# A change to a kernel

A Trainium2 kernel in raw Bass. Each change is traced through the code before it is run; then its result is given, and at the end why.

## The inputs

From the reference program:

~~~python
kernel_name = 'mk_conv_attn_hybrid_d2_conv_nchw384_r4_2e5aeb'
~~~

The reference program's inputs, by name, type and shape:

~~~text
x: float32 [32, 96, 32, 32]
L0_conv_qkv_w: float32 [96, 288]
L0_conv_proj_w: float32 [96, 96]
L0_conv_proj_b: float32 [96]
L0_conv_ln_g: float32 [96]
L0_conv_ln_b: float32 [96]
L0_conv_fc1_w: float32 [96, 384]
L0_conv_fc1_b: float32 [384]
L0_conv_fc2_w: float32 [384, 96]
L0_conv_fc2_b: float32 [96]
L1_attn_Wk: float32 [96, 96]
L1_attn_Wq: float32 [96, 96]
L1_attn_Wv: float32 [96, 96]
L1_attn_Wp: float32 [96, 96]
L1_attn_bp: float32 [96]
L1_ffn_W1: float32 [384, 96]
L1_ffn_b1: float32 [384]
L1_ffn_W2: float32 [96, 384]
L1_ffn_b2: float32 [96]
~~~

## The kernel

This version passes the check below. Parts that the changes do not touch are left out, as marked.

~~~python
import concourse.bass as bass
from concourse import mybir
from contextlib import ExitStack
import math
FP32 = mybir.dt.float32
BF16 = mybir.dt.bfloat16
U32 = mybir.dt.uint32
ALU = mybir.AluOpType
ACT = mybir.ActivationFunctionType
AX = mybir.AxisListType
BATCH, C, SIDE = 32, 96, 32
L = SIDE * SIDE
P = 128
TILES = L // P
BANK = 512
# ... lines 16 to 19 left out
HEADS, HD = 6, C // 6
ROWS = L * C // HD
NHEADS = BATCH * HEADS
PW = 3 * HD // 2
PACK = PW + HD + PW
STACK = 6 * HD
# ... lines 26 to 28 left out
NEG = -1.0e30
def _bcast(ap, axis, n):
    ap = ap.unsqueeze(axis)
    shape = list(ap.shape)
    shape[axis] = n
    return ap.broadcast_to(shape)
def _above(sem_wait, sem, value):
    if not isinstance(value, int) or value > 0:
        sem_wait(sem, value)
def _constants(nc, ctx):
    def sb(name, shape, dt=FP32):
        return ctx.enter_context(nc.sbuf_tensor(name, shape, dt))
    w = {}
    w["ident"] = sb("ident", [P, P])
    w["ident_bf"] = sb("ident_bf", [P, P], BF16)
    w["mask_queries"] = sb("mask_queries", [P, P], BF16)
# ... lines 45 to 62 left out
def prepare(nc, w, A):
    ctx = ExitStack()
    with ctx:
        def sb(name, shape, dt=FP32):
            return ctx.enter_context(nc.sbuf_tensor(name, shape, dt))
        def sem(name):
            return ctx.enter_context(nc.semaphore(name))
# ... lines 70 to 95 left out
        bank = [ctx.enter_context(nc.psum_tensor(f"prep{i}", [P, BANK], FP32)) for i in range(8)]
# ... lines 97 to 121 left out
        with nc.Block() as block:
# ... lines 123 to 129 left out
            def _(pool):
# ... lines 131 to 134 left out
                link(pool.affine_select(out=w["ident"][:, :], in_=w["ident"][:, :], compare_op=ALU.not_equal,
                                        fill=1.0, base=0, pattern=[[-1, P]], channel_multiplier=1), 2)
                link(pool.memset(w["ident_bf"][:, :], 0.0), 3)
                link(pool.affine_select(out=w["ident_bf"][:, :], in_=w["ident_bf"][:, :], compare_op=ALU.not_equal,
                                        fill=1.0, base=0, pattern=[[-1, P]], channel_multiplier=1), 4)
                link(pool.memset(w["mask_queries"][:, :], 0.0), 5)
                link(pool.affine_select(out=w["mask_queries"][:, :], in_=w["mask_queries"][:, :],
                                        compare_op=ALU.is_ge, fill=NEG, base=0, pattern=[[-1, P]],
                                        channel_multiplier=1), 6)
                n = 6
                for name, size, value in (("group_mean", GN_CH, 1.0 / GN_CH),
# ... lines 146 to 148 left out
                    link(pool.affine_select(out=v, in_=v, compare_op=ALU.is_ge, fill=0.0, base=0,
                                            pattern=[[-size, C // size], [0, size]], channel_multiplier=1), n + 2)
                    link(pool.affine_select(out=v, in_=v, compare_op=ALU.is_ge, fill=0.0, base=size - 1,
                                            pattern=[[size, C // size], [0, size]], channel_multiplier=-1), n + 3)
                    n += 3
                link(pool.memset(w["centre"][:, :], -1.0 / C), n + 1)
                link(pool.affine_select(out=w["centre"][:, :], in_=w["centre"][:, :], compare_op=ALU.not_equal,
                                        fill=1.0 - 1.0 / C, base=0, pattern=[[-1, C]], channel_multiplier=1), n + 2)
# ... lines 157 to 205 left out
            def _(pe):
# ... lines 207 to 218 left out
                for k in range(CHUNKS):
                    mm = pe.transpose(bank[7][:, k * C:(k + 1) * C], w2_raw[:, k * P:(k + 1) * P], idn[0:C, 0:C])
# ... lines 221 to 227 left out
def _pipeline(eng, body, items, stages, unroll, ahead=0):
    first = -(-(stages + 2) // unroll) * unroll
    count = (items - ahead - first) // unroll
    last = first + count * unroll
    def peeled(i):
        body(i, i % unroll, i // unroll, lambda s: 0 <= i - s < items)
    for i in range(-ahead, first):
        peeled(i)
    with eng.Fori(0, count) as k:
        for r in range(unroll):
            body(k * unroll + (first + r), r, k + first // unroll, lambda s: True)
    for i in range(last, items + stages - 1):
        peeled(i)
def _dmas(lap, slot, back, slots):
    return (lap + ((slot - back) // slots + 1)) * 16
def conv_block(nc, w, x_in, x1, rows):
    with ExitStack() as ctx:
        def sb(name, shape, dt=FP32):
            return ctx.enter_context(nc.sbuf_tensor("cb_" + name, shape, dt))
        def sem(name):
            return ctx.enter_context(nc.semaphore("cb_" + name))
        X = sb("x", [C, 2, L])
        XR = sb("x_again", [C, 2, L])
        X1 = sb("x1", [C, 2, L])
        XS = sb("xs", [C, 2, L])
# ... lines 253 to 256 left out
        QKV = sb("qkv", [P, 2, TILES, 4 * C])
# ... lines 258 to 264 left out
        KH = sb("k_hat", [P, 2, TILES, C])
        XN = sb("xn", [P, 2, TILES, C])
# ... lines 267 to 272 left out
        OH = sb("o_hat", [P, TILES, C])
        AM = sb("attn_matrix", [C, C])
        MM = sb("query_matrix", [C, C])
        XNT = sb("xn_t", [C, L])
        OHT = sb("o_hat_t", [C, L])
# ... lines 278 to 288 left out
        pq, pt, pf, po = (ctx.enter_context(nc.psum_tensor("cb_ps_" + n, [P, 2 * BANK], FP32))
                          for n in ("qkv", "turn", "hidden", "out"))
        KV, M_, G_ = po[0:C, 0:C], po[0:C, C:2 * C], po[0:C, 2 * C:2 * C + 3]
# ... lines 292 to 300 left out
        S = {n: sem(n) for n in names}
        def halves(ps):
            return ps[:, :].rearrange("p (a n) -> p a n", a=2)[:, :, 0:4 * C]
        with nc.Block() as block:
            @block.sync
            def _(sp):
                def body(i, r, lap, on):
# ... lines 308 to 326 left out
            def _(dve):
                def body(i, r, lap, on):
# ... lines 329 to 365 left out
                    if on(1):
                        dve.wait_ge(S["squares"], 2 * i)
                        dve.tensor_reduce(VS[:, :], SQ[:, :, 2 * C:3 * C], AX.X, ALU.add)
                        dve.tensor_reduce(NS[:, :, :],
                                          SQ[:, :, 0:2 * C].rearrange("p t (h d) -> p t h d", d=LIN_DIM),
                                          AX.X, ALU.add).then_inc(S["norm_sums"], 1)
# ... lines 372 to 375 left out
                        dve.tensor_tensor(XN[:, q, :, :], QKV[:, q, :, 3 * C:4 * C], _bcast(XRS[:, :], 2, C),
                                          ALU.mult).then_inc(S["xn_ready"], 1)
                        dve.tensor_tensor(KH[:, q, :, :].rearrange("p t (h d) -> p t h d", d=LIN_DIM),
                                          QKV[:, q, :, C:2 * C].rearrange("p t (h d) -> p t h d", d=LIN_DIM),
                                          _bcast(KR[:, :, :], 3, LIN_DIM), ALU.mult).then_inc(S["khat_ready"], 1)
                    if on(-1):
                        dve.wait_ge(x_loaded[q], _dmas(lap, r, -1, 2))
                        for a in range(2):
                            dve.bn_stats(STATS[:, a, :], X[:, q, a * BANK:(a + 1) * BANK]).then_inc(S["bn_parts"], 1)
                        dve.wait_ge(S["bn_parts"], 2 * i + 4)
                        _above(dve.wait_ge, S["g_done"], i + 1)
                    if on(3):
                        dve.wait_ge(S["out_done"], i - 2)
                        dve.wait_ge(xr_loaded[q], _dmas(lap, r, 3, 2))
                        _above(dve.wait_ge, x1_stored[q], _dmas(lap, r, 5, 2))
                        _above(dve.wait_ge, S["a_psum"], TILES * (i - 4))
                        dve.scalar_tensor_tensor(out=X1[:, q, :], in0=po[0:C, :], scalar=w["out_bias"][:, 0:1],
                                                 in1=XR[:, q, :], op0=ALU.add, op1=ALU.add).then_inc(S["x1_ready"], 1)
                    if on(-1):
                        dve.bn_aggr(MV[:, 0:2], STATS[:, :, :]).then_inc(S["bn_done"], 1)
                        dve.wait_ge(S["bn_done"], i + 2)
                        dve.scalar_tensor_tensor(out=MV[:, 2:3], in0=MV[:, 0:1], scalar=MV[:, 0:1], in1=MV[:, 1:2],
                                                 op0=ALU.mult, op1=ALU.add).then_inc(S["mv_ready"], 1)
                    if on(2):
                        dve.wait_ge(S["u_done"], i - 1)
                        dve.wait_ge(S["qv_ready"], i - 1)
                        _above(dve.wait_ge, S["ohat_ready"], i - 2)
# ... lines 403 to 406 left out
                    if on(0):
# ... lines 408 to 410 left out
                        _above(dve.wait_ge, S["u_done"], i - 1)
                        dve.tensor_scalar(XS[:, r, :], X[:, r, :], GS[:, 0:1], GV[:, 2:3], ALU.subtract,
                                          ALU.mult).then_inc(S["xs_ready"], 1)
                _pipeline(dve, body, BATCH, 7, 2, ahead=1)
            @block.gpsimd
            def _(pool):
                def body(i, r, lap, on):
                    q = (r + 1) % 2
                    if on(3):
                        pool.wait_ge(S["o_scale"], i - 2)
                        _above(pool.wait_ge, S["oht_psum"], i - 3)
                        pool.tensor_tensor(OH[:, :, :].rearrange("p t (h d) -> p (t h) d", d=LIN_DIM),
                                           O[:, :, :].rearrange("p t (h d) -> p (t h) d", d=LIN_DIM),
                                           _bcast(OI[:, :], 2, LIN_DIM), ALU.mult).then_inc(S["ohat_ready"], 1)
                    if on(5):
                        pool.wait_ge(S["a_scale"], i - 4)
                        _above(pool.wait_ge, rows_stored[q], _dmas(lap, r, 7, 2))
                        v = PK[:, q, :, PW:PW + HD].bitcast(FP32).rearrange("p (t j) d -> p t j d", j=HEADS)
                        pool.tensor_tensor(v, AQKV[:, q, :, 2 * C:3 * C].rearrange("p t (j d) -> p t j d", d=HD),
                                           _bcast(_bcast(ASC[:, q, :], 2, HEADS), 3, HD),
                                           ALU.mult).then_inc(S["v_ready"], 1)
                        pool.wait_ge(S["high_ready"], i - 4)
                        _above(pool.wait_ge, S["low_ready"], i - 5)
                        pool.tensor_tensor(AR1[:, :, :, :], AQK[:, :, :, :], part(q, 0),
                                           ALU.subtract).then_inc(S["rest_ready"], 1)
                    if on(1):
                        pool.wait_ge(S["norm_roots"], 2 * i)
                        pool.tensor_tensor(QV[:, q, :, :].rearrange("p t (h d) -> p t h d", d=LIN_DIM),
                                           QKV[:, q, :, 2 * C:3 * C].rearrange("p t (h d) -> p t h d", d=LIN_DIM),
                                           _bcast(NR[:, q, :, 0:8], 3, LIN_DIM), ALU.mult).then_inc(S["qv_ready"], 1)
                    if on(5):
                        pool.tensor_tensor(part(q, 1), AQK[:, :, :, :], part(q, 0),
                                           ALU.subtract).then_inc(S["mid_ready"], 1)
                _pipeline(pool, body, BATCH, 7, 2)
            @block.scalar
            def _(act):
                def body(i, r, lap, on):
# ... lines 448 to 451 left out
                    if on(2):
                        act.wait_ge(S["xnt_psum"], i - 1)
                        act.activation(XNT[:, :], pt[0:C, :], ACT.Copy).then_inc(S["xnt_ready"], 1)
# ... lines 455 to 461 left out
                    if on(1):
                        for t in range(TILES):
                            act.wait_ge(S["qkv_psum"], 8 * (i - 1) + t + 1)
                            act.activation(QKV[:, q, t, :], pq[:, (t % 2) * BANK:(t % 2) * BANK + 4 * C],
                                           ACT.Copy).then_inc(S["qkv_copied"], 1)
# ... lines 467 to 470 left out
                    if on(3):
                        act.wait_ge(S["oht_psum"], i - 2)
                        act.activation(OHT[:, :], pt[0:C, :], ACT.Copy).then_inc(S["oht_ready"], 1)
                    if on(5):
                        act.wait_ge(S["qk_ready"], i - 4)
                        _above(act.wait_ge, rows_stored[q], _dmas(lap, r, 7, 2))
                        act.activation(part(q, 0), AQK[:, :, :, :], ACT.Copy).then_inc(S["high_ready"], 1)
# ... lines 478 to 486 left out
                    if on(2):
                        for k in range(CHUNKS):
                            for a in range(2):
                                act.wait_ge(S["fc1_psum"], 6 * (i - 2) + 2 * k + a + 1)
                                act.activation(HT[:, r, k, a * BANK:(a + 1) * BANK], pf[:, a * BANK:(a + 1) * BANK],
                                               ACT.Silu, bias=w["fc1_bias"][:, k:k + 1]).then_inc(S["hid_ready"], 1)
                    if on(4):
                        for t in range(TILES):
                            act.wait_ge(S["a_psum"], TILES * (i - 4) + t + 1)
                            if t == 0:
                                _above(act.wait_ge, S["v_ready"], i - 5)
                                _above(act.wait_ge, S["a_sums"], i - 4)
                            act.activation(AQKV[:, r, t, :], pq[:, (t % 2) * BANK:(t % 2) * BANK + 3 * C], ACT.Copy)
                            act.activation(ASQ[:, t, :], pq[:, (t % 2) * BANK + 3 * C:(t % 2) * BANK + 4 * C],
                                           ACT.Square).then_inc(S["a_copied"], 1)
                _pipeline(act, body, BATCH, 7, 2)
            @block.tensor
            def _(pe):
                def hidden(i, k):
                    for a in range(2):
                        if k:
                            pe.wait_ge(S["hid_ready"], 6 * (i - 2) + 2 * k + a - 1)
                        pe.matmul(pf[:, a * BANK:(a + 1) * BANK], w["fc1"][:, k * P:(k + 1) * P],
                                  XNT[:, a * BANK:(a + 1) * BANK], start=True, stop=True).then_inc(S["fc1_psum"], 1)
                def body(i, r, lap, on):
                    q = (r + 1) % 2
                    if on(2):
                        pe.wait_ge(S["xn_ready"], i - 1)
                        _above(pe.wait_ge, S["oht_ready"], i - 3)
                        for t in range(TILES):
                            mm = pe.transpose(pt[0:C, t * P:(t + 1) * P], XN[:, r, t, :], w["ident"][:, :])
                        mm.then_inc(S["xnt_psum"], 1)
# ... lines 519 to 521 left out
                    if on(2):
                        for t in range(TILES):
                            mm = pe.matmul(KV, KH[:, r, t, :], QKV[:, r, t, 2 * C:3 * C], start=(t == 0),
                                           stop=(t == TILES - 1))
                        mm.then_inc(S["kv_done"], 1)
# ... lines 527 to 530 left out
                    if on(1):
                        pe.wait_ge(S["xs_ready"], i)
                        for t in range(TILES):
# ... lines 534 to 539 left out
                            pe.matmul(pq[:, (t % 2) * BANK:(t % 2) * BANK + 4 * C], XS[:, q, t * P:(t + 1) * P],
# ... lines 541 to 545 left out
                    if on(3):
# ... lines 547 to 549 left out
                        for t in range(TILES):
                            mm = pe.transpose(pt[0:C, t * P:(t + 1) * P], OH[:, t, :], w["ident"][:, :])
                        mm.then_inc(S["oht_psum"], 1)
                    if on(2):
                        pe.wait_ge(S["xnt_ready"], i - 1)
                        _above(pe.wait_ge, S["o_ready"], i - 2)
                        hidden(i, 0)
                    if on(3):
                        if on(2):
                            pe.wait_ge(S["m_ready"], i - 1)
                        for a in range(2):
                            half = slice(a * BANK, (a + 1) * BANK)
                            for k in range(CHUNKS):
                                pe.matmul(po[0:C, half], w["fc2"][:, k, :], HT[:, q, k, half], start=(k == 0),
                                          stop=False)
                            if a == 0:
                                pe.wait_ge(S["oht_ready"], i - 2)
                            mm = pe.matmul(po[0:C, half], w["proj"][:, :], OHT[:, half], start=False, stop=True)
                        mm.then_inc(S["out_done"], 1)
                    if on(2):
                        hidden(i, 1)
                        hidden(i, 2)
                    if on(4):
                        for t in range(TILES):
                            if t >= 2:
                                pe.wait_ge(S["a_copied"], 8 * (i - 4) + t - 1)
                            elif on(1):
                                pe.wait_ge(S["qkv_copied"], 8 * (i - 1) + t + 7)
                            elif on(5):
                                pe.wait_ge(S["a_copied"], 8 * (i - 5) + t + 7)
                            pe.matmul(pq[:, (t % 2) * BANK:(t % 2) * BANK + 4 * C], X1[:, r, t * P:(t + 1) * P],
                                      w["w_attn"][:, :], start=True, stop=True).then_inc(S["a_psum"], 1)
                    if on(2):
                        pe.wait_ge(S["m_ready"], i - 1)
                        pe.wait_ge(S["hid_ready"], 6 * (i - 1))
                        for t in range(TILES):
                            c0 = (t // 4) * BANK + (t % 4) * C
                            mm = pe.matmul(pf[:, c0:c0 + C], XS[:, r, t * P:(t + 1) * P], MM[:, :], start=True,
                                           stop=True)
                        mm.then_inc(S["u_done"], 1)
                _pipeline(pe, body, BATCH, 7, 2)
def _score_units():
    half = TILES // 2
    units = [[(kb, kb, 1) for kb in range(half)], [(kb, kb, 1) for kb in range(half, TILES)]]
    units += [[(kb, half, half)] for kb in range(half)]
    units += [[(kb, kb + 1, half - 1 - kb), (TILES - 2 - kb, TILES - 1 - kb, kb + 1)] for kb in range(half - 1)]
    return units
def _quarter(qb):
    half = TILES // 2
    return qb if qb < half else TILES - 1 - qb
def causal_attention(nc, w, rows, att):
# ... lines 601 to 620 stand in the diff
        def pb(name, shape, dt=FP32):
            return ctx.enter_context(nc.psum_tensor("at_ps_" + name, shape, dt))
        def sem(name):
            return ctx.enter_context(nc.semaphore("at_" + name))
        ST = sb("stacks", [P, SLOTS, TILES, PACK], U32)
        SPREAD = sb("spread", [P, SLOTS, 2, TILES, P], BF16)
        TURNED = sb("turned", [P, SLOTS, 2, TILES, P], BF16)
# ... lines 628 to 636 stand in the diff
        RC = sb("recip", [P, TILES])
# ... lines 638 to 655 stand in the diff
        with nc.Block() as block:
            @block.sync
            def _(sp):
                def body(i, r, lap, on):
                    if on(0):
                        _above(sp.wait_ge, S["spread"], i)
                        sp.dma_start(ST[:, r, :, :], src[i]).then_inc(loaded[r], 16)
                    if on(1):
                        q = (r - 1) % SLOTS
                        if not on(0):
                            sp.wait_ge(S["spread"], i)
# ... lines 667 to 679 stand in the diff
            def _(pool):
                pool.memset(V[:, :, :, HD:VW], 0.0).then_inc(S["zeros_set"], 1)
                pool.wait_ge(S["zeros_set"], 1)
                pool.memset(V[:, :, :, HD:HD + 1], 1.0)
                pool.memset(SPREAD[:, :, :, :, STACK:P], 0.0).then_inc(S["ends_set"], 1)
                pool.wait_ge(S["ends_set"], 1)
                pool.memset(SPREAD[:, :, 0, :, STACK:STACK + 2], 1.0)
# ... lines 687 to 692 stand in the diff
                        _above(pool.wait_ge, turned_in[r], _dmas(lap, r, SLOTS, SLOTS))
                        v = ST[:, r, :, PW:PW + HD].bitcast(FP32)
                        pool.tensor_tensor(V[:, r, :, 0:HD], v, ONE[:, :, :].broadcast_to([P, TILES, HD]), ALU.mult)
                        k, q = ST[:, r, :, 0:PW], ST[:, r, :, PW + HD:PACK]
                        ks, qs = (SPREAD[:, r, m, :, 0:STACK].bitcast(U32) for m in range(2))
                        h = HD // 2
                        pool.tensor_copy(ks[:, :, 0:3 * h], k)
                        pool.tensor_copy(ks[:, :, 3 * h:5 * h], k[:, :, 0:2 * h])
                        pool.tensor_copy(ks[:, :, 5 * h:6 * h], k[:, :, 0:h])
                        pool.tensor_copy(qs[:, :, 0:3 * h].rearrange("p t (m d) -> p t m d", m=3),
                                         q[:, :, 0:h].rearrange("p t (m d) -> p t m d", m=1)
                                         .broadcast_to([P, TILES, 3, h]))
                        pool.tensor_copy(qs[:, :, 3 * h:5 * h].rearrange("p t (m d) -> p t m d", m=2),
# ... lines 706 to 750 stand in the diff
                        mm = pe.matmul(pk[:, bank_k, c0:c0 + n * P], KT[:, slot, kb * P:(kb + 1) * P],
                                       QT[:, slot, q0 * P:(q0 + n) * P], start=(c0 == 0), stop=True,
                                       skip_group_check=True)
                        c0 += n * P
                    mm.then_inc(S["k_scores"], 1)
                def values(h, slot, v):
                    u = (v + DIAG) % NU
                    if u < DIAG:
                        pe.wait_ge(S["masked"], h + 1)
# ... lines 760 to 863 stand in the diff
    with ExitStack() as ctx:
        def sb(name, shape, dt=FP32):
            return ctx.enter_context(nc.sbuf_tensor("ff_" + name, shape, dt))
        def sem(name):
            return ctx.enter_context(nc.semaphore("ff_" + name))
        AR = sb("att_rows", [P, 2, TILES, C])
        X1 = sb("x1", [C, 2, L])
        AT = sb("att_t", [C, L])
        X2 = sb("x2", [C, GB, L])
        SQ = sb("squares", [P, TILES, C])
        VS = sb("var_sums", [P, TILES])
        VR = sb("var_roots", [P, TILES])
        SCALE = sb("scale", [P, TILES])
        XN = sb("xn", [P, 2, TILES, C])
        XNT = sb("xn_t", [C + 1, L])
        Y1 = sb("hidden", [P, GB, CHUNKS, L])
        Y2 = sb("ffn", [C, GB, L])
        OUT = sb("out", [C, 2, L])
        G1, G2 = sb("max1", [P, GB * CHUNKS]), sb("max2", [C, GB])
        ROW = sb("row_of_ones", [1, P])
        M1, M2 = sb("group_max1", [P, 4]), sb("group_max2", [C, 4])
        pt, py, pc, pf = (ctx.enter_context(nc.psum_tensor("ff_ps_" + n, [P, 2 * BANK], FP32))
                          for n in ("turn", "out", "centred", "hidden"))
        xc = pc[:, :].rearrange("p (a n) -> p a n", a=2)[:, :, 0:4 * C]
        a_loaded = [sem(f"att_loaded{i}") for i in range(2)]
        x_loaded = [sem(f"x1_loaded{i}") for i in range(2)]
        stored = [sem(f"stored{i}") for i in range(2)]
        names = ("ones_set att_turned att_copied y_done x2_ready xc_done squares var_sums var_roots scale xn_ready "
                 "xn_turned xnt_ready y1_psum y1_copied y1_max max1 all_max1 scale1 gelu h_ready y2_psum y2_ready "
                 "y2_max max2 all_max2 scale2 limited out_ready").split()
        S = {n: sem(n) for n in names}
        def groups(eng, body):
            body(0, lambda j: j, GB)
            with eng.Fori(1, GROUPS) as g:
                body(g, lambda j: g * GB + j, GB)
            body(GROUPS, lambda j: GROUPS * GB + j, REST)
        def first(g):
            return isinstance(g, int) and g == 0
        with nc.Block() as block:
            @block.sync
            def _(sp):
                def load(j, entry):
                    sp.dma_start(AR[:, j % 2, :, :], att[entry].rearrange("(t p) c -> p t c", p=P)
                                 ).then_inc(a_loaded[j % 2], 16)
                    sp.dma_start(X1[:, j % 2, :], x1[entry]).then_inc(x_loaded[j % 2], 16)
                def body(g, n, size):
                    for j in range(GB):
                        if not first(g):
                            sp.wait_ge(S["out_ready"], n(j + 1) - GB)
                            sp.dma_start(y_out[n(j) - GB], OUT[:, j % 2, :]).then_inc(stored[j % 2], 16)
                        if size == GB:
                            sp.wait_ge(S["att_turned"], n(j + 1))
                            sp.wait_ge(S["x2_ready"], n(j + 1))
                            load(j, n(j + 2))
                    if size == REST:
                        for j in range(REST):
                            sp.wait_ge(S["x2_ready"], n(j + 1))
                            sp.dma_start(y_out[n(j)], X2[:, j, :]).then_inc(stored[j % 2], 16)
                load(0, 0)
                load(1, 1)
                groups(sp, body)
                for r in range(2):
                    sp.wait_ge(stored[r], 16 * (BATCH // 2))
            @block.tensor
            def _(pe):
                pe.wait_ge(S["ones_set"], 2)
                def body(g, n, size):
                    full = size == GB
                    def hidden(j, k):
                        for a in range(2):
                            if k or j:
                                pe.wait_ge(S["y1_copied"], 6 * n(j) + 2 * k + a - 1)
                            pe.matmul(pf[:, a * BANK:(a + 1) * BANK], w["w1"][:, k * P:(k + 1) * P],
                                      XNT[:, a * BANK:(a + 1) * BANK], start=True, stop=True
# ... lines 938 to 943 left out
                    def spread_max(M, name, all_name, g):
                        parts = M.shape[0]
                        pe.wait_ge(S[name], 2 * g + 2)
                        pe.matmul(pc[0:parts, BANK:BANK + 1], ROW[:, 0:parts], M[0:1, 1:2], start=True, stop=True
                                  ).then_inc(S[all_name], 1)
                    for j in range(size + 2):
                        if full and j >= 2:
                            pe.wait_ge(S["xn_ready"], n(j - 1))
                            for t in range(TILES):
                                mm = pe.transpose(pt[0:C, t * P:(t + 1) * P], XN[:, j % 2, t, :], w["ident"][:, :])
                            mm.then_inc(S["xn_turned"], 1)
                        if full and 1 <= j <= size:
                            pe.wait_ge(S["x2_ready"], n(j))
                            for t in range(TILES):
                                c0 = (t // 4) * BANK + (t % 4) * C
                                mm = pe.matmul(pc[:, c0:c0 + C], X2[:, j - 1, t * P:(t + 1) * P], w["centre"][:, :],
                                               start=True, stop=True)
                            mm.then_inc(S["xc_done"], 1)
                        if j < size:
# ... lines 963 to 965 left out
                            for t in range(TILES):
                                mm = pe.transpose(pt[0:C, t * P:(t + 1) * P], AR[:, j % 2, t, :], w["ident"][:, :])
                            mm.then_inc(S["att_turned"], 1)
# ... lines 969 to 973 left out
                        if j < size:
# ... lines 975 to 979 left out
                            for a in range(2):
                                half = slice(a * BANK, (a + 1) * BANK)
                                mm = pe.matmul(py[0:C, half], w["wp"][:, :], AT[:, half], start=True, stop=True)
                            mm.then_inc(S["y_done"], 1)
# ... lines 984 to 992 left out
                    for j in range(size):
# ... lines 994 to 996 left out
                        for k in range(CHUNKS):
                            pe.wait_ge(S["h_ready"], 3 * n(j) + k + 1)
                            for a in range(2):
                                half = slice(a * BANK, (a + 1) * BANK)
                                mm = pe.matmul(banks[0:C, half], w["w2"][:, k, :], Y1[:, j, k, half], start=(k == 0),
                                               stop=(k == CHUNKS - 1))
                        mm.then_inc(S["y2_psum"], 1)
                groups(pe, body)
            @block.scalar
            def _(act):
                def body(g, n, size):
                    full = size == GB
                    for j in range(size + 2):
                        if full and j >= 2:
                            act.wait_ge(S["xn_turned"], n(j - 1))
                            act.activation(XNT[0:C, :], pt[0:C, :], ACT.Copy).then_inc(S["xnt_ready"], 1)
                        if j < size:
                            act.wait_ge(S["att_turned"], n(j + 1))
                            act.activation(AT[:, :], pt[0:C, :], ACT.Copy).then_inc(S["att_copied"], 1)
# ... lines 1016 to 1022 left out
                        if full and j >= 2:
                            for k in range(CHUNKS):
                                for a in range(2):
                                    act.wait_ge(S["y1_psum"], 6 * n(j - 2) + 2 * k + a + 1)
                                    act.activation(Y1[:, j - 2, k, a * BANK:(a + 1) * BANK],
# ... lines 1028 to 1042 left out
            def _(dve):
                dve.memset(ROW[:, :], 1.0).then_inc(S["ones_set"], 1)
                dve.memset(XNT[C:C + 1, :], 1.0).then_inc(S["ones_set"], 1)
                def group_scale(g, entry, peak, maxima, M, name, all_name, scale_name):
                    dve.wait_ge(S[peak], entry)
                    dve.tensor_reduce(M[:, 0:1], maxima[:, :], AX.X, ALU.max).then_inc(S[name], 1)
                    dve.wait_ge(S[all_name], 2 * g + 1)
                    dve.tensor_reduce(M[0:1, 1:2], pc[0:1, 0:M.shape[0]], AX.X, ALU.max).then_inc(S[name], 1)
# ... lines 1051 to 1055 left out
                def body(g, n, size):
# ... lines 1057 to 1062 left out
                    def output(j):
# ... lines 1064 to 1066 left out
                        if j >= 2:
                            dve.wait_ge(stored[j % 2], (g * (GB // 2) + (j // 2 - GB // 2)) * 16)
                        dve.scalar_tensor_tensor(out=OUT[:, j % 2, :], in0=Y2[:, j, :], scalar=-LIMIT,
                                                 in1=X2[:, j, :], op0=ALU.max, op1=ALU.add
                                                 ).then_inc(S["out_ready"], 1)
# ... lines 1072 to 1074 left out
                    for j in range(max(size + 2, GB)):
                        if not first(g) and j < GB:
                            output(j)
                        if full and 1 <= j <= size:
                            q = (j - 1) % 2
                            dve.wait_ge(S["squares"], n(j))
                            dve.tensor_reduce(VS[:, :], SQ[:, :, :], AX.X, ALU.add).then_inc(S["var_sums"], 1)
# ... lines 1082 to 1089 left out
                        if j < size:
                            dve.wait_ge(S["y_done"], n(j + 1))
                            if not first(g):
                                dve.wait_ge(S["out_ready"], n(j + 1) - GB)
# ... lines 1094 to 1147 left out
~~~

## The check

Each version is built for the chip and then run in the instruction-level simulator with its race detector on. The run must end, and the outputs must be finite and agree with the reference within bounds. A version can fail by a data race, a semaphore race, a deadlock, NaN or inf, wrong values, a read of memory that it has not written, or a refusal by the build. The simulator fills memory that was never written with NaN and refuses most reads of bytes that still belong to an earlier tile.

## Change 1, to the kernel above

~~~diff
--- before.py
+++ after.py
@@ -601,20 +601,23 @@
     scale = C ** -0.5
     UNITS = _score_units()
     NU = len(UNITS)
-    QUNITS = [(qb, k0, min(BANK, (qb + 1) * P - k0)) for qb in range(TILES)
-              for k0 in range(0, (qb + 1) * P, BANK)]
-    NQ = len(QUNITS)
-    SLOTS = 4
     DIAG = 2
+    HALF = TILES // 2
     RING = NU - DIAG
+    SLOTS = 6
     BATCH_UNITS = 3
-    QBANKS, KBANKS = 3, 2
-    LAG = 4
-    VALUES_LAG = LAG + 2
-    MAX_TURN, OUT_TURN = 3, 8
+    KBANKS = 2
+    QBANKS = 4
+    QROWS = [(7, 0), (6, 2), (5, 0), (4, 2), (3, 0), (2, 1), (1, 2), (0, 3)]
+    QFREE = [-2, 0, 1, 2, 3, 3, 4, 4]
+    NQ = len(QROWS)
+    QSTEP = [0, 1, 2, 3, 5, 6, 7, 8]
+    LAG = 8
+    VALUES_LAG = LAG + 4
+    MAX_TURN, MAX_COPY, MAX_SEND = 3, 3, 4
+    OUT_COPY, OUT_TURN = 3, 6
+    OUT_QROW = 6
     VW = 32
-    OUT_QUNIT = -(-NQ * (OUT_TURN + 1) // NU) - 1
-    HALF = TILES // 2
     with ExitStack() as ctx:
         def sb(name, shape, dt=FP32):
             return ctx.enter_context(nc.sbuf_tensor("at_" + name, shape, dt))
@@ -628,9 +631,9 @@
         V = sb("v", [P, SLOTS, TILES, VW])
         KT = TURNED[:, :, 0, :, :].rearrange("p s t n -> p s (t n)")
         QT = TURNED[:, :, 1, :, :].rearrange("p s t n -> p s (t n)")
-        MX = sb("unit_max", [P, 2, TILES, 2])
-        NM = sb("neg_max", [P, TILES])
-        MP = sb("max_parts", [P, TILES, 32], BF16)
+        NM = sb("neg_max", [P, 2, TILES])
+        MP = sb("max_parts", [P, 2, P], BF16)
+        MT = sb("max_rows", [2 * TILES, 2, P], BF16)
         PR = sb("probs", [P, RING, BANK])
         DP = sb("diag_probs", [P, 2, DIAG, BANK])
         TICK = sb("tick", [P, 2])
@@ -638,18 +641,18 @@
         ONE = sb("one", [P, 1, 1])
         OT = sb("out_t", [P, 2 * P])
         AT = sb("att", [P, SLOTS, TILES, HD])
-        pq = pb("queries", [P, QBANKS, BANK])
+        pq = pb("queries", [P, QBANKS * BANK])
         pk = pb("keys", [P, KBANKS, BANK])
-        pv = pb("values", [P, 2, BANK])
+        pv = pb("values", [P, 2 * P])
         bank = pb("turn", [P, BANK])
-        turned = bank[:, :].bitcast(BF16)
-        out_t = [pv[:, i, 0:2 * P] for i in range(2)]
+        max_ps = bank[:, 2 * P:2 * P + P // 2].bitcast(BF16)
         out_ps = bank[:, 0:2 * P].rearrange("p (t d) -> p t d", d=VW)
         loaded = [sem(f"loaded{i}") for i in range(SLOTS)]
         stored = [sem(f"stored{i}") for i in range(SLOTS)]
         turned_in = [sem(f"turned_in{i}") for i in range(SLOTS)]
-        names = ("zeros_set one_set ends_set masked max_set parts_set spread q_scores unit_max head_max "
-                 "max_high max_parts max_turned max_ready k_scores probs values out_copied out_turned recip out_ready").split()
+        max_in = [sem(f"max_in{i}") for i in range(SLOTS)]
+        names = ("zeros_set one_set ends_set parts_set masked spread q_scores row_max max_high max_parts max_turned "
+                 "max_copied k_scores probs values out_copied out_turned recip out_ready").split()
         S = {n: sem(n) for n in names}
         src = rows.rearrange("b l (j n) -> (b l j) n", n=PACK).rearrange("(h t p) n -> h p t n", t=TILES, p=P)
         dst = att.rearrange("b l (j d) -> (b l j) d", d=HD).rearrange("(h t p) d -> h p t d", t=TILES, p=P)
@@ -667,13 +670,13 @@
                         sp.dma_start_transpose(TURNED[:, q, :, :, :].rearrange("p m t n -> p (m t) n"),
                                                SPREAD[:, q, :, :, :].rearrange("p m t n -> p (m t n)")
                                                ).then_inc(turned_in[q], 16)
-                    if on(5):
-                        q = (r - 5) % SLOTS
-                        sp.wait_ge(S["out_ready"], i - 4)
-                        sp.dma_start(dst[i - 5][:, 0:HALF, :], AT[:, q, 0:HALF, :]).then_inc(stored[q], 16)
-                        sp.dma_start(dst[i - 5][:, HALF:TILES, :], AT[:, q, TILES - 1:HALF - 1:-1, :]
+                    if on(6):
+                        q = (r - 6) % SLOTS
+                        sp.wait_ge(S["out_ready"], i - 5)
+                        sp.dma_start(dst[i - 6][:, 0:HALF, :], AT[:, q, 0:HALF, :]).then_inc(stored[q], 16)
+                        sp.dma_start(dst[i - 6][:, HALF:TILES, :], AT[:, q, TILES - 1:HALF - 1:-1, :]
                                      ).then_inc(stored[q], 16)
-                _pipeline(sp, body, NHEADS, 6, SLOTS)
+                _pipeline(sp, body, NHEADS, 7, SLOTS)
                 for r in range(SLOTS):
                     sp.wait_ge(stored[r], 2 * 16 * (NHEADS // SLOTS))
             @block.gpsimd
@@ -687,6 +690,14 @@
                 pool.memset(ONE[:, :, :], 1.0).then_inc(S["one_set"], 1)
                 pool.wait_ge(S["one_set"], 1)
                 def body(i, r, lap, on):
+                    if on(4):
+                        slot = (r - 4) % SLOTS
+                        pool.wait_ge(S["probs"], NU * (i - 4) + DIAG)
+                        pool.tensor_tensor(TICK[:, slot % 2:slot % 2 + 1], ONE[:, :, 0], ONE[:, :, 0], ALU.mult)
+                        blocks = DP[:, slot % 2, :, :].rearrange("p u (t n) -> p (u t) n", n=P)
+                        pool.affine_select(out=blocks, in_=blocks, compare_op=ALU.is_ge, fill=0.0, base=0,
+                                           pattern=[[0, TILES], [1, P]], channel_multiplier=-1
+                                           ).then_inc(S["masked"], 1)
                     if on(0):
                         pool.wait_ge(loaded[r], _dmas(lap, r, 0, SLOTS))
                         _above(pool.wait_ge, S["values"], NU * (i - SLOTS + 1))
@@ -706,45 +717,38 @@
                                          q[:, :, h:2 * h].rearrange("p t (m d) -> p t m d", m=1)
                                          .broadcast_to([P, TILES, 2, h]))
                         pool.tensor_copy(qs[:, :, 5 * h:6 * h], q[:, :, 2 * h:3 * h]).then_inc(S["spread"], 1)
-                    if on(3):
-                        slot = (r - 3) % SLOTS
-                        pool.wait_ge(S["probs"], NU * (i - 3) + DIAG)
-                        pool.tensor_tensor(TICK[:, slot % 2:slot % 2 + 1], ONE[:, :, 0], ONE[:, :, 0], ALU.mult)
-                        blocks = DP[:, slot % 2, :, :].rearrange("p u (t n) -> p (u t) n", n=P)
-                        pool.affine_select(out=blocks, in_=blocks, compare_op=ALU.is_ge, fill=0.0, base=0,
-                                           pattern=[[0, TILES], [1, P]], channel_multiplier=-1
-                                           ).then_inc(S["masked"], 1)
-                _pipeline(pool, body, NHEADS, 5, SLOTS)
+                _pipeline(pool, body, NHEADS, 7, SLOTS)
             @block.tensor
             def _(pe):
-                def turn_max(h, bank_read):
+                def turn_max(h, slot):
                     pe.wait_ge(S["max_parts"], h + 1)
-                    bank_read()
-                    for t in range(TILES):
-                        mm = pe.transpose(turned[96:128, t * P:(t + 1) * P], MP[:, t, :], w["ident_bf"][:, :])
-                    mm.then_inc(S["max_turned"], 1)
-                def turn_out(h, bank_read):
+                    _above(pe.wait_ge, S["out_ready"], h - 2)
+                    pe.transpose(max_ps[:, :], MP[:, slot % 2, :], w["ident_bf"][:, :]
+                                 ).then_inc(S["max_turned"], 1)
+                def turn_out(h, turned):
                     pe.wait_ge(S["out_copied"], h + 1)
-                    bank_read()
+                    _above(pe.wait_ge, S["out_ready"], h)
+                    if turned:
+                        pe.wait_ge(S["max_copied"], h + 3)
                     for a in range(2):
                         mm = pe.transpose(bank[:, a * P:(a + 1) * P], OT[:, a * P:(a + 1) * P], w["ident"][:, :])
                     mm.then_inc(S["out_turned"], 1)
                 def query_scores(h, r, lap, u):
                     slot = (r - 2) % SLOTS
-                    qb, k0, n = QUNITS[u]
+                    qb, b0 = QROWS[u]
                     if u == 0:
                         pe.wait_ge(turned_in[slot], _dmas(lap, r, 2, SLOTS))
-                    _above(pe.wait_ge, S["unit_max"], NQ * h + u - QBANKS + 1)
-                    diag = k0 + n == (qb + 1) * P
-                    mm = pe.matmul(pq[:, u % QBANKS, 0:n], QT[0:STACK, slot, qb * P:(qb + 1) * P],
-                                   KT[0:STACK, slot, k0:k0 + n], start=True, stop=True)
-                    if diag:
-                        mm = pe.matmul(pq[:, u % QBANKS, n - P:n], w["ident_bf"][:, :], w["mask_queries"][:, :],
-                                       start=False, stop=True, skip_group_check=True)
-                    mm.then_inc(S["q_scores"], 1)
-                def key_scores(h, slot, u):
+                    _above(pe.wait_ge, S["row_max"], NQ * h + QFREE[u])
+                    n = (qb + 1) * P
+                    for k0 in range(0, n, BANK):
+                        m = min(BANK, n - k0)
+                        pe.matmul(pq[:, b0 * BANK + k0:b0 * BANK + k0 + m], QT[0:STACK, slot, qb * P:n],
+                                  KT[0:STACK, slot, k0:k0 + m], start=True, stop=True)
+                    pe.matmul(pq[:, b0 * BANK + n - P:b0 * BANK + n], w["ident_bf"][:, :], w["mask_queries"][:, :],
+                              start=False, stop=True, skip_group_check=True).then_inc(S["q_scores"], 1)
+                def key_scores(h, slot, lands, u):
                     if u == 0:
-                        pe.wait_ge(S["max_ready"], h + 1)
+                        pe.wait_ge(max_in[slot], lands)
                     _above(pe.wait_ge, S["probs"], NU * h + u - KBANKS + 1)
                     bank_k, c0 = (slot * NU + u) % KBANKS, 0
                     for kb, q0, n in UNITS[u]:
@@ -760,104 +764,91 @@
                     else:
                         pe.wait_ge(S["probs"], NU * h + u + 1)
                     if v == 0:
-                        _above(pe.wait_ge, S["out_copied"], h - 1)
+                        _above(pe.wait_ge, S["out_copied"], h)
                     probs = DP[:, slot % 2, u, :] if u < DIAG else PR[:, u - DIAG, :]
                     c0 = 0
                     for kb, q0, n in UNITS[u]:
                         for qb in range(q0, q0 + n):
                             row, col = VW * _quarter(qb), P * (qb // HALF)
-                            mm = pe.matmul(out_t[slot % 2][row:row + VW, col:col + P], V[:, slot, kb, :],
+                            mm = pe.matmul(pv[row:row + VW, col:col + P], V[:, slot, kb, :],
                                            probs[:, c0:c0 + P],
                                            start=(v == 0), stop=True, skip_group_check=True)
                             c0 += P
                     mm.then_inc(S["values"], 1)
                 def body(i, r, lap, on):
-                    def out_read():
-                        _above(pe.wait_ge, S["out_ready"], i - 4)
-                    def max_read():
-                        if on(3):
-                            pe.wait_ge(S["max_ready"], i - 2)
-                        else:
-                            out_read()
-                    nq = 0
                     for u in range(NU):
                         if u == MAX_TURN and on(3):
-                            turn_max(i - 3, out_read)
+                            turn_max(i - 3, (r - 3) % SLOTS)
                         if on(2):
-                            want = -(-NQ * (u + 1) // NU)
-                            while nq < want:
-                                query_scores(i - 2, r, lap, nq)
-                                nq += 1
-                        back = 3 if u >= LAG else 4
+                            for nq in range(NQ):
+                                if QSTEP[nq] == u:
+                                    query_scores(i - 2, r, lap, nq)
+                        back, k = 3 - (u - LAG) // NU, (u - LAG) % NU
                         if on(back):
-                            key_scores(i - back, (r - back) % SLOTS, (u - LAG) % NU)
-                        back = 3 if u >= VALUES_LAG else 4
-                        v = (u - VALUES_LAG) % NU
+                            key_scores(i - back, (r - back) % SLOTS, _dmas(lap, r, back, SLOTS), k)
+                        back, v = 3 - (u - VALUES_LAG) // NU, (u - VALUES_LAG) % NU
                         if on(back) and v % BATCH_UNITS == BATCH_UNITS - 1:
-                            for w in range(v - BATCH_UNITS + 1, v + 1):
-                                values(i - back, (r - back) % SLOTS, w)
-                        if u == OUT_TURN and on(4):
-                            turn_out(i - 4, max_read)
-                _pipeline(pe, body, NHEADS, 5, SLOTS)
+                            for x in range(v - BATCH_UNITS + 1, v + 1):
+                                values(i - back, (r - back) % SLOTS, x)
+                        if u == OUT_TURN and on(5):
+                            turn_out(i - 5, on(3))
+                _pipeline(pe, body, NHEADS, 7, SLOTS)
             @block.scalar
             def _(act):
                 def body(i, r, lap, on):
                     for u in range(NU):
-                        back = 3 if u >= LAG else 4
+                        back, k = 3 - (u - LAG) // NU, (u - LAG) % NU
                         if on(back):
-                            v = (u - LAG) % NU
-                            act.wait_ge(S["k_scores"], NU * (i - back) + v + 1)
-                            slot = (r - back) % SLOTS
-                            if v < DIAG:
-                                if v == 0:
-                                    _above(act.wait_ge, S["values"], NU * (i - back - 1))
-                                probs = DP[:, slot % 2, v, :]
+                            h, slot = i - back, (r - back) % SLOTS
+                            act.wait_ge(S["k_scores"], NU * h + k + 1)
+                            if k < DIAG:
+                                if k == 0:
+                                    _above(act.wait_ge, S["values"], NU * (h - 1))
+                                probs = DP[:, slot % 2, k, :]
                             else:
-                                _above(act.wait_ge, S["values"], NU * (i - back - 1) + v - DIAG + 1)
-                                probs = PR[:, v - DIAG, :]
-                            act.activation(probs, pk[:, (slot * NU + v) % KBANKS, :], ACT.Exp,
+                                _above(act.wait_ge, S["values"], NU * (h - 1) + k - DIAG + 1)
+                                probs = PR[:, k - DIAG, :]
+                            act.activation(probs, pk[:, (slot * NU + k) % KBANKS, :], ACT.Exp,
                                            scale=scale).then_inc(S["probs"], 1)
-                        if u == OUT_TURN - 2 and on(4):
-                            act.wait_ge(S["values"], NU * (i - 3))
-                            act.activation(OT[:, :], out_t[r % 2], ACT.Copy).then_inc(S["out_copied"], 1)
-                _pipeline(act, body, NHEADS, 5, SLOTS)
+                        if u == MAX_COPY and on(3):
+                            act.wait_ge(S["max_turned"], i - 2)
+                            _above(act.wait_ge, max_in[(r - 5) % SLOTS], _dmas(lap, r, 5, SLOTS))
+                            act.activation(MT[:, (r - 3) % 2, :], max_ps[0:2 * TILES, :], ACT.Copy
+                                           ).then_inc(S["max_copied"], 1)
+                        if u == MAX_SEND and on(3):
+                            q = (r - 3) % SLOTS
+                            act.wait_ge(S["max_copied"], i - 2)
+                            act.dma_start(QT[STACK:STACK + 2, q, :], MT[:, q % 2, :]).then_inc(max_in[q], 16)
+                        if u == OUT_COPY and on(5):
+                            act.wait_ge(S["values"], NU * (i - 4))
+                            act.activation(OT[:, :], pv[:, :], ACT.Copy).then_inc(S["out_copied"], 1)
+                _pipeline(act, body, NHEADS, 7, SLOTS)
             @block.vector
             def _(dve):
-                dve.memset(MX[:, :, :, :], -3.0e38).then_inc(S["max_set"], 1)
                 dve.memset(MP[:, :, :], 0.0).then_inc(S["parts_set"], 1)
-                dve.wait_ge(S["max_set"], 1)
                 dve.wait_ge(S["parts_set"], 1)
                 def body(i, r, lap, on):
-                    for u, (qb, k0, n) in enumerate(QUNITS):
+                    for u, (qb, b0) in enumerate(QROWS):
                         if on(2):
                             dve.wait_ge(S["q_scores"], NQ * (i - 2) + u + 1)
-                            dve.tensor_reduce(MX[:, r % 2, qb, k0 // BANK:k0 // BANK + 1], pq[:, u % QBANKS, 0:n], AX.X,
-                                              ALU.max).then_inc(S["unit_max"], 1)
-                        if u == 0 and on(3):
-                            dve.wait_ge(S["head_max"], i - 2)
-                            _above(dve.wait_ge, S["max_turned"], i - 3)
-                            dve.tensor_copy(MP[:, :, 0], NM[:, :]).then_inc(S["max_high"], 1)
-                        if u == 1 and on(3):
-                            dve.wait_ge(S["max_high"], i - 2)
-                            dve.tensor_tensor(MP[:, :, 1], NM[:, :], MP[:, :, 0],
-                                              ALU.subtract).then_inc(S["max_parts"], 1)
-                        if u == 3 and on(3):
-                            dve.wait_ge(S["max_turned"], i - 2)
-                            dve.tensor_copy(QT[96:128, (r - 3) % SLOTS, :], turned[96:128, :]
-                                            ).then_inc(S["max_ready"], 1)
-                        if u == OUT_QUNIT and on(4):
-                            dve.wait_ge(S["out_turned"], i - 3)
+                            dve.tensor_reduce(NM[:, r % 2, qb:qb + 1], pq[:, b0 * BANK:b0 * BANK + (qb + 1) * P], AX.X,
+                                              ALU.max, negate=True).then_inc(S["row_max"], 1)
+                        if u == OUT_QROW and on(5):
+                            q = (r - 5) % SLOTS
+                            dve.wait_ge(S["out_turned"], i - 4)
                             dve.reciprocal(RC[:, :], out_ps[:, :, HD]).then_inc(S["recip"], 1)
-                            dve.wait_ge(S["recip"], i - 3)
-                            _above(dve.wait_ge, stored[r], 2 * _dmas(lap, r, 8, SLOTS))
-                            dve.tensor_tensor(AT[:, r, :, :], out_ps[:, :, 0:HD], _bcast(RC[:, :], 2, HD),
+                            dve.wait_ge(S["recip"], i - 4)
+                            _above(dve.wait_ge, stored[q], 2 * _dmas(lap, r, 5 + SLOTS, SLOTS))
+                            dve.tensor_tensor(AT[:, q, :, :], out_ps[:, :, 0:HD], _bcast(RC[:, :], 2, HD),
                                               ALU.mult).then_inc(S["out_ready"], 1)
                     if on(2):
-                        dve.wait_ge(S["unit_max"], NQ * (i - 1))
-                        _above(dve.wait_ge, S["max_parts"], i - 2)
-                        dve.tensor_reduce(NM[:, :], MX[:, r % 2, :, :], AX.X, ALU.max,
-                                          negate=True).then_inc(S["head_max"], 1)
-                _pipeline(dve, body, NHEADS, 5, SLOTS)
+                        dve.wait_ge(S["row_max"], NQ * (i - 1))
+                        _above(dve.wait_ge, S["max_turned"], i - 3)
+                        dve.tensor_copy(MP[:, r % 2, 0:TILES], NM[:, r % 2, :]).then_inc(S["max_high"], 1)
+                        dve.wait_ge(S["max_high"], i - 1)
+                        dve.tensor_tensor(MP[:, r % 2, TILES:2 * TILES], NM[:, r % 2, :], MP[:, r % 2, 0:TILES],
+                                          ALU.subtract).then_inc(S["max_parts"], 1)
+                _pipeline(dve, body, NHEADS, 7, SLOTS)
 def project_and_ffn(nc, w, att, x1, y_out):
     LIMIT = QB - QEPS
     REST = BATCH - GROUPS * GB
~~~

### Trace

1. The hunks, in order.
 - Constants: SLOTS 4→6, QBANKS 3→4, LAG 8, VALUES_LAG 12, new QROWS/QFREE/QSTEP, MAX_COPY 3, MAX_SEND 4, OUT_COPY 3, OUT_TURN 6.
 - SBUF: MX is gone, NM is [P,2,8], MP is [P,2,128] BF16, MT is [16,2,128] BF16.
 - PSUM: pq is 4 banks flat, pv is [P,256], and max_ps is a BF16 view of turn-bank columns 256..319.
 - Semaphores: max_in[6] and row_max/max_copied are new; max_set, unit_max, head_max and max_ready go.
 - SP: stores move to on(6). Pool: the masking moves ahead of the spread, at on(4).
 - PE: whole-row query scores, one max transpose, and one values accumulator.
 - ACT: copies the max rows and sends them by DMA into QT. DVE: one reduce per row, and the maxima split at the end of the body.

2. Loop bounds. NU = 2+4+3 = 9 and NHEADS = 192. `_pipeline(...,7,6)` gives first = ceil(9/6)*6 = 12, count = 30 and last = 192, with peeled trips up to 197. Head 191 finishes values and output at i=196 and is stored at i=197. The final stored wait is 2*16*32 per slot, matching 32 heads per slot.

3. Step mapping. `back, k = 3-(u-8)//9`: u=0..7 gives back 4, k=1..8; u=8 gives back 3, k=0. Values: u=0..2 gives back 5, v=6..8; u=3..8 gives back 4, v=0..5. Batches issue at u=5, 8 and 2, so every unit appears exactly once.

4. Query banks. Is each bank free before reuse? Row 0 (banks 0,1) waits 8h-2, so the previous head's rows 4 and 5 are reduced. Row 1 (banks 2,3) waits 8h, covering rows 6 and 7. Row 2 waits 1, row 3 waits 2, rows 4 and 5 (banks 0 and 1) wait 3, rows 6 and 7 (banks 2 and 3) wait 4. Each count covers the last user. Row qb=4 has n=640: matmuls of 512 and 128, each with `start=True` in its own bank. The mask adds onto the last 128 columns, whose bits were just set. Every instruction stays inside one bank. The DVE reduce spans two banks, and the Trainium skill's errata page says one instruction may read multiple PSUM banks.

5. DVE maxima. NM is filled under `row_max`, and `dve.wait_ge(S["row_max"], NQ*(i-1))` covers all eight rows of head i-2. MP parity r%2 waits `max_turned` ≥ i-3, so head i-4 has been transposed. `max_high` separates the high write from the subtraction. Could NM be rewritten under the old subtraction? Head i-2's q_scores follow, on PE, turn_max(i-4), which waited for that head's `max_parts`. That closes it. MP columns 16..127 are zero from the memset.

6. The new max route. The transpose writes [128,128] BF16; 64 fp32 columns hold 128 BF16. Rows 0..7 are high and 8..15 low, as `max_ps[0:2*TILES,:]` reads. The DMA sends MT [16,128] to QT[96:98] of [2,1024]. In flat order, partition t lands at row 96 column 128t and partition 8+t at row 97. Both sides hold 2048 elements. KT rows 96,97 are ones; rows 98..127 are zeros in both halves after the crossbar transpose. So -max high plus low is added as before. Shapes differ while counts agree; whether the builder demands equal shapes is not printed. Both sides take partitions from dim 0 only, the rule the Trainium skill's DMA page gives.

7. MT and max_in. ACT writes MT parity (i-3)%2 after `max_in[(r-5)%6]` reaches `_dmas(lap,r,5,6)`: for r=5, 16(lap+1); for r=0, 16·lap. Both are head i-5, the previous user of that parity. The send waits `max_copied` ≥ i-2, a true completion. PE key unit 0 waits `_dmas(lap,r,3,6)`, the full 16 increments of that head. Each slot has its own semaphore and one DMA in flight.

8. Turn bank. Three engines touch it.
 - turn_max(i-3) waits `out_ready` ≥ i-5, so the last output, head i-6, is read.
 - The prior max copy by ACT is ordered through key_scores' max_in wait one trip earlier, even in early trips with no turn_out.
 - turn_out(i-5) waits `max_copied` ≥ i-2 (head i-3 copied) and `out_ready` ≥ i-5.
 ACT and DVE reads therefore never overlap: DVE's follows out_turned, which follows the copy. In the tail on(3) is false and the last copies were already observed through max_in.

9. pv. With one buffer, `values` v=0 waits `out_copied` ≥ h, so head h-1 is copied. Unit 2 covers qb 4..7, one per quadrant, each with start; later columns find their bits clear and overwrite, then accumulate. ACT's copy waits values NU*(i-4), all of head i-5, and no later values are issued before it completes.

10. Does pv share a bank with `turn`? pv is 1 KiB wide, after six full banks. If PSUM tensors were packed, turn columns 0..255 would sit in pv's bank, and turn_out at u=6 would clear bits amid head i-4's accumulation that began at u=5. Bank-granular placement puts turn in bank 7 instead. The total is at most 8 banks either way. The printed lines do not show the raw allocator's rounding, so this stays open.

11. Deadlock walk, middle trip i. PE u=3 turn_max needs DVE's end of trip i-1, which needs only rows from PE trip i-1 and max_turned of trip i-2. ACT u=3 needs key unit 4, issued by PE at u=3, then max_turned. PE u=5 needs probs through k=4 and out_copied, both ACT u=3. PE u=6 needs out_copied and max_copied, same place. PE u=8 needs probs through k=7 of head i-4 (ACT u=6) and max_in (sent at ACT u=4). DVE's row 6 output block needs turn_out at PE u=6, already passed by row 6's step 7. Pool masks head i-4 after PE u=0; PE needs that mask only at u=2 of trip i+1. No cycle appears.

12. Slot reuse. Spread of head i waits values NU*(i-5), head i-6 complete, and its transpose landed. The crossbar write to TURNED for head i-1 follows that spread, so the keys, queries and max rows of head i-7 are consumed. The PR wait NU*(h-1)+k-1 covers the previous head's v=k-2. DP parity survives since 6 is even. AT slot (r-5)%6 waits `2*_dmas(lap,r,11,6)`, the store of head i-11. OT is rewritten only after values issued behind the earlier turn_out.

13. Names and space. max_set and max_ready have no remaining waits in the changed code. ST 12288, SPREAD and TURNED 24576 each, V 6144, PR 14336, DP 8192 and AT 3072 bytes come to about 93 KB, well short of the limit alone.

14. Weighing. No race, cycle, stale row or miscount was found. The riskiest new access is the DMA into QT[96:98], closed by `pe.wait_ge(max_in[slot], lands)`. The residual risks are the half-bank pv placement and the unequal DMA shapes; neither follows from the printed lines. The forecast is that the version passes.

Verdict before the run: it passes the check (chance of passing: 75 in 100).

### Result

The version passed the check. It also gave the right result on a Trainium2 chip.

## Why change 1 passed

A near version failed with a data race:

~~~text
PsumBankConflict: PSUM bank conflict (core 0): Activation READ(at_ps_values) and the earlier PE WRITE(at_ps_values) both use PSUM bank 6, partitions 0-31, and nothing orders them: the earlier instruction is PE instruction #2226 and engine Activation is only synchronized with PE instructions through #2210.
Prior Instruction I-4541 :  PE Matmult out=[dt.float32@at_ps_values_set+384:[[512, 32], [1, 128]]] in=[dt.float32@at_probs_set+1408:[[3584, 128], [1, 128]], dt.float32@at_v_set+320:[[1536, 128], [1, 32]]] start_tensor_calc=False stop_tensor_calc=True tile_size=(128, 32) tile_position=(0, 0)  update:S[at_values]++1
[cut]
~~~

From that version to this one (the hunks that bear on the fault; 5 others are left out):

~~~diff
--- before.py
+++ after.py
@@ -644,5 +644,5 @@
         pq = pb("queries", [P, QBANKS * BANK])
         pk = pb("keys", [P, KBANKS, BANK])
-        pv = pb("values", [P, 2, 2 * P])
+        pv = pb("values", [P, 2 * P])
         bank = pb("turn", [P, BANK])
         max_ps = bank[:, 2 * P:2 * P + P // 2].bitcast(BF16)
@@ -762,5 +765,5 @@
                         pe.wait_ge(S["probs"], NU * h + u + 1)
                     if v == 0:
-                        _above(pe.wait_ge, S["out_copied"], h - 1)
+                        _above(pe.wait_ge, S["out_copied"], h)
                     probs = DP[:, slot % 2, u, :] if u < DIAG else PR[:, u - DIAG, :]
                     c0 = 0
@@ -768,5 +771,5 @@
                         for qb in range(q0, q0 + n):
                             row, col = VW * _quarter(qb), P * (qb // HALF)
-                            mm = pe.matmul(pv[row:row + VW, slot % 2, col:col + P], V[:, slot, kb, :],
+                            mm = pe.matmul(pv[row:row + VW, col:col + P], V[:, slot, kb, :],
                                            probs[:, c0:c0 + P],
                                            start=(v == 0), stop=True, skip_group_check=True)
@@ -819,5 +822,5 @@
                         if u == OUT_COPY and on(5):
                             act.wait_ge(S["values"], NU * (i - 4))
-                            act.activation(OT[:, :], pv[:, (r - 5) % 2, :], ACT.Copy).then_inc(S["out_copied"], 1)
+                            act.activation(OT[:, :], pv[:, :], ACT.Copy).then_inc(S["out_copied"], 1)
                 _pipeline(act, body, NHEADS, 7, SLOTS)
             @block.vector
~~~

The easiest place to break was the values bank. PE accumulates head h there while ACT may still be copying head h-1. The passing version keeps them apart with `_above(pe.wait_ge, S["out_copied"], h)` before unit v=0. ACT's `act.wait_ge(S["values"], NU * (i - 4))` holds its copy until head i-5 is complete.

The near version had `pv = pb("values", [P, 2, 2 * P])`. Its two 1 KiB halves fill one 2 KiB bank, and its wait was only for h-1. Head h could therefore write one half during the copy of the other.

The message shows this. The PE write at `at_ps_values_set+384` is half 1, column 128. `at_v_set+320` is slot 1, key block 2, and `at_probs_set+1408` is ring entry 2, so this is v=2 of a slot-1 head. ACT was synchronized with PE only through #2210, before #2226. The read was likely the copy of the preceding head from half 0; its operand is not printed.

The deciding rule is in the message and in the Trainium skill's PSUM page: two engines must be ordered per bank and quadrant, even at disjoint columns. That page reports collisions on trn2 giving errors and wrong data. The near version on a chip: not run.

The trace in hindsight. The forecast was right. Step 9 decided it: v=0 "waits `out_copied` ≥ h", and ACT waits for all nine units of head i-5.

Step 11 is false where it says DVE's end of trip i-1 "needs only rows from PE trip i-1 and max_turned of trip i-2". DVE also passes its row-6 block first, so it needs `out_turned` ≥ i-5 from PE's u=6 of trip i-1, and the old stores. Those come earlier, so no cycle arises.

Steps 6 and 10 left doubts open. The build accepted the unequal DMA shapes. The clean run indicates `turn` does not share bank 6: DVE's output reads there would be unordered with the values issued at u=8.

To carry over. To carry over: when a PSUM accumulator is double-buffered or its buffers are merged, work out whether the halves share a 2 KiB bank and a quadrant; if they do, the writer of head h must wait for the other engine's copy of head h-1, despite disjoint columns.
